# A change to a kernel

A Trainium2 kernel in raw Bass. Each change is traced through the code before it is run; then its result is given, and at the end why.

## The inputs

The reference program's inputs, by name, type and shape:

~~~text
x: float32 [4, 1024, 512]
cond_1024: float32 [4, 512]
itok_BxS_2_50255: int32 [4, 1024]
L0_cond_Wq1: float32 [512, 512]
L0_cond_bq1: float32 [512]
L0_cond_Wq2: float32 [512, 512]
L0_cond_bq2: float32 [512]
L0_cond_Wk1: float32 [512, 512]
L0_cond_bk1: float32 [512]
L0_cond_Wk2: float32 [512, 512]
L0_cond_bk2: float32 [512]
L0_cond_Wv: float32 [1024, 512]
L0_cond_bv: float32 [512]
L0_cond_alpha: float32 []
L1_cond_time_maa_k: float32 [512]
L1_cond_time_maa_r: float32 [512]
L1_cond_w_recept: float32 [512, 512]
L1_cond_w_key: float32 [16, 512, 1024]
L1_cond_w_value: float32 [16, 1024, 512]
~~~

## The kernel

This version passes the check below. Parts that the changes do not touch are left out, as marked.

~~~python
from contextlib import ExitStack
import concourse.bass as bass
from concourse import mybir
F32 = mybir.dt.float32
F32R = mybir.dt.float32r
I32 = mybir.dt.int32
U32 = mybir.dt.uint32
ACT = mybir.ActivationFunctionType
ALU = mybir.AluOpType
AX = mybir.AxisListType
P = 128
HASH_PRIME = 5099
MIN_CAPACITY = 4
def build(nc, A):
    B, S, D = A["x"].shape
    E, _, F = A["w_key"].shape
    N = B * S
    CAP = max(MIN_CAPACITY, N // E)
    DC = D // P
    J = S // P
    JH = J // 2
    SH = S // 2
    FC = F // P
    CT = CAP // P
    NT = B * J
    SCALE = 1.0 / float(D) ** 0.5
    RAW = 4
# ... lines 28 to 35 left out
    x_v = A["x"].rearrange("b (p j) d -> b p (j d)", p=P)
    out_v = A["out"].rearrange("b (p j) d -> b p (j d)", p=P)
    wkey_v = A["w_key"].rearrange("e (c p) f -> e p c f", p=P)
    wval_v = A["w_value"].rearrange("e (k p) d -> e p k d", p=P)
    with ExitStack() as ctx:
        def sem(name):
            return ctx.enter_context(nc.semaphore(name))
        def alloc(stack):
            return lambda name, shape, dt: stack.enter_context(nc.sbuf_tensor(name, shape, dt))
        sb = alloc(ctx)
        ident = sb("ident", [P, P], F32)
        mean_w = sb("mean_w", [P, P], F32)
        mk_row = sb("mk_row", [P, D], F32)
        mr_row = sb("mr_row", [P, D], F32)
        scat_idx = sb("scat_idx", [P, NT], I32)
        gath_idx = sb("gath_idx", [P, NT], I32)
        idx_now = sb("idx_now", [P, J], I32)
        dx = sb("dx", [P, D], F32)
        with ExitStack() as room:
            row_t = alloc(room)("row_t", [P, CT, D], F32)
        xk = sb("xk", [P, 2, D], F32)
# ... lines 57 to 63 stand in the diff
        with ExitStack() as room:
            sbs = alloc(room)
            wq_raw = sbs("wq_raw", [P, DC, D], F32)
            wk_raw = sbs("wk_raw", [P, DC, D], F32)
            wv2_raw = sbs("wv2_raw", [P, DC, D], F32)
            wqT_hi = sbs("wqT_hi", [P, DC, D], F32R)
            wqT_lo = sbs("wqT_lo", [P, DC, D], F32R)
            wkT_hi = sbs("wkT_hi", [P, DC, D], F32R)
            wkT_lo = sbs("wkT_lo", [P, DC, D], F32R)
            tok = sbs("tok", [P, NT], I32)
            e_int = sbs("e_int", [P, NT], I32)
            e_f = sbs("e_f", [P, NT], F32)
            own_i = sbs("own_i", [P, NT], I32)
            own_f = sbs("own_f", [P, NT], F32)
            onehot = sbs("onehot", [P, B, J, E], F32)
            rank = sbs("rank", [P, B, J, E], F32)
            tot = sbs("tot", [P, B, E], F32)
            earlier = sbs("earlier", [P, B, E], F32)
            pos = sbs("pos", [P, NT], F32)
            keep = sbs("keep", [P, NT], F32)
            slot = sbs("slot", [P, NT], F32)
            diff = sbs("diff", [P, NT], F32)
        x1 = sb("x1", [P, NT * D], F32)
        with ExitStack() as room:
            sba = alloc(room)
            x_in = sba("x_in", [P, JH, D], F32)
            m_hi = sba("m_hi", [P, DC, D], F32R)
            m_lo = sba("m_lo", [P, DC, D], F32R)
            wv_hi = sba("wv_hi", [P, DC, D], F32R)
            wv_lo = sba("wv_lo", [P, DC, D], F32R)
            xT_hi = sba("xT_hi", [P, DC, S], F32R)
            xT_lo = sba("xT_lo", [P, DC, S], F32R)
            z_hi = sba("z_hi", [P, DC, SH], F32R)
            z_lo = sba("z_lo", [P, DC, SH], F32R)
            prob = sba("prob", [P, S], F32)
            prob_t = sba("prob_t", [P, S], F32)
            pT_hi = sba("pT_hi", [P, J, P], F32R)
            pT_lo = sba("pT_lo", [P, J, P], F32R)
            with ExitStack() as inner:
                sbs = alloc(inner)
                wv1_raw = sbs("wv1_raw", [P, DC, D], F32)
# ... lines 105 to 114 stand in the diff
            v_hi = sba("v_hi", [P, J, D], F32R)
            v_lo = sba("v_lo", [P, J, D], F32R)
        with ExitStack() as room:
            alloc(room)("below", [P, (RAW + 2 * UNITS) * 2 * D - 2 * D], F32)
            xr_early = alloc(room)("xr_early", [P, 2, D], F32)
        with ExitStack() as room:
            sbm = alloc(room)
            w_raw = sbm("w_raw", [P, RAW, 2 * D], F32)
            wu_hi = sbm("wu_hi", [P, UNITS, 2 * D], F32R)
            wu_lo = sbm("wu_lo", [P, UNITS, 2 * D], F32R)
            with ExitStack() as inner:
                sbf = alloc(inner)
                xrT_hi = sbf("xrT_hi", [P, 2, D], F32R)
                xrT_lo = sbf("xrT_lo", [P, 2, D], F32R)
            with ExitStack() as inner:
                wr_raw = alloc(inner)("wr_raw", [P, DC, D], F32)
            xe_hi = sbm("xe_hi", [P, DC, CAP], F32R)
            xe_lo = sbm("xe_lo", [P, DC, CAP], F32R)
            h_hi = sbm("h_hi", [P, FC, CAP], F32R)
            h_lo = sbm("h_lo", [P, FC, CAP], F32R)
            xrow = sbm("xrow", [P, CT, D], F32)
            with ExitStack() as inner:
                xr = alloc(inner)("xr", [P, 2, D], F32)
            relu = sbm("relu", [P, 2, CAP], F32)
            hsq = sbm("hsq", [P, 2, CAP], F32)
            y_out = sbm("y_out", [P, CT, D], F32)
            wrT_hi = sbm("wrT_hi", [P, DC, D], F32R)
            wrT_lo = sbm("wrT_lo", [P, DC, D], F32R)
            gate_early = sbm("gate_early", [P, 3, D], F32)
        with ExitStack() as room:
            sbf = alloc(room)
            y_got = sbf("y_got", [P, J, D], F32)
            res = sbf("res", [P, RES, D], F32)
            gate = sbf("gate", [P, J, D], F32)
        ps = ctx.enter_context(nc.psum_tensor("ps", [P, 8, 512], F32))
        score_ps = ps[:, 0:2, :].rearrange("p a n -> p (a n)")
        row_ps = ps[:, 5, :]
# ... lines 152 to 170 stand in the diff
        tr_done, tr_hi, tr_lo = sem("tr_done"), sem("tr_hi"), sem("tr_lo")
        p_blocks, p_act, p_dve, p_hi, p_lo = (sem(n) for n in ("p_blocks", "p_act", "p_dve", "p_hi", "p_lo"))
        out_done, out_hi, out_free = sem("out_done"), sem("out_hi"), sem("out_free")
        s_done, max_done, exp_done = sem("s_done"), sem("max_done"), sem("exp_done")
        row_done, row_ok, x1_ok = sem("row_done"), sem("row_ok"), sem("x1_ok")
        shift_out, shift_in = sem("shift_out"), sem("shift_in")
        scattered = [sem(f"scattered{i}") for i in range(2)]
        t_done, t_hi, t_lo = sem("t_done"), sem("t_hi"), sem("t_lo")
        r_blocks, r_act, r_dve = sem("r_blocks"), sem("r_act"), sem("r_dve")
        v_used, w_hi, w_lo = sem("v_used"), sem("w_hi"), sem("w_lo")
        h_done, relu_ok, h_hi_ok, h_lo_ok = sem("h_done"), sem("relu_ok"), sem("h_hi_ok"), sem("h_lo_ok")
        y_done, y_copied = sem("y_done"), sem("y_copied")
        y_stored = [sem(f"y_stored{i}") for i in range(CT)]
        xr_ok, g_t_done, g_t_hi, g_t_lo = sem("xr_ok"), sem("g_t_done"), sem("g_t_hi"), sem("g_t_lo")
        g_done, gate_ok, res_ok = sem("g_done"), sem("gate_ok"), sem("res_ok")
        y_here = [sem(f"y_here{i}") for i in range(J)]
        stored = [sem(f"stored{i}") for i in range(RES)]
        settled = sem("settled")
        dve_chain, pool_chain = sem("dve_chain"), sem("pool_chain")
# ... lines 190 to 196 stand in the diff
            return OUT0 + 24 * b + k
        def PV(b, i):
            return OUT(b, 12 + i if i < 3 else 16 + i)
        def HI(b, k):
            return HI0 + 16 * b + k
        def W(e, u):
            return UNITS * e + u
        def MT(e, g):
            return DC + 2 * e + g
        def half(p):
            return 1 - p
        def query(i):
            return (i + JH) % J
        POOL_SCALES = (3, 7)
        def block_move(a, c):
            return (ps[32 * c:32 * c + 32, 2:4, :].rearrange("p g (k a n) -> p (g k) a n", a=4, n=32)[:, :, a, :],
                    prob_t[32 * a:32 * a + 32, :].rearrange("p (k c n) -> p k c n", c=4, n=32)[:, :, c, :])
        def row_move(a, c):
            return (ps[32 * c:32 * c + 32, 0:2, :].rearrange("p g (k t a n) -> p (g k) t a n", t=CT, a=4, n=32)
                    [:, :, :, a, :],
                    row_t[32 * a:32 * a + 32, :, :].rearrange("p t (k c n) -> p k t c n", c=4, n=32)[:, :, :, c, :])
        EARLY = 3
        def gate_tile(b, k):
            return k if not isinstance(b, int) or b else (1, 2, 3, 0, 4, 5, 6, 7)[k]
        def pool_scales(k):
            return k in POOL_SCALES
        def scaled_at(b, k):
            mine = [i for i in range(J) if pool_scales(i) == pool_scales(k)]
            return len(mine) * b + mine.index(k) + 1
        def gate_at(b, k):
            return gate_early[:, k, :] if isinstance(b, int) and b == 0 and k < EARLY else gate[:, k, :]
        def tile(b, j):
            return x1[:, bass.ds((b * J + j) * D, D)]
        def batch_of(view, b):
            return view[b] if isinstance(b, int) else view[bass.ds(b, 1)].rearrange("a p n -> (a p) n")
        block = ctx.enter_context(nc.Block())
# ... lines 233 to 241 stand in the diff
                sp.wait_ge(tr_done, after + 1)
                sp.dma_start(x_in_flat, batch_of(x_v, b)[:, h * JH * D:(h + 1) * JH * D]).then_inc(ld_x, 16)
            def load_residual(b):
                sp.dma_start(x1[:, bass.ds(b * J * D, J * D)], batch_of(x_v, b)).then_inc(ld_x1, 16)
            def load_row(b):
                sp.dma_start(b_row[:], crow_dram[bass.ds(b, 1), :].partition_broadcast(P)).then_inc(ld_brow, 16)
            load_half(0, 1, TR(0, 3))
            sp.dma_start(wv2_raw[:], A["Wv"][D:2 * D, :].rearrange("(c p) e -> p c e", p=P)).then_inc(ld_wv2, 16)
            sp.wait_ge(crow_ok, 1)
            sp.dma_start(crow_dram, crow4[:]).then_inc(crow_stored, 16)
            load_half(1, 0, TR(0, 7))
            sp.wait_ge(wv_lo_ok, 1)
            load_residual(0)
            sp.wait_ge(crow_stored, 16)
            load_row(0)
            sp.wait_ge(consts_ok, 1)
            sp.dma_start(xk_dram[0:N, :].rearrange("(p r) d -> p r d", p=P),
                         dx[:].unsqueeze(1).broadcast_to((P, N // P, D))).then_inc(zeroed, 16)
            def batch_loads(b, last):
                load_half(b, 1, TR(b, 3))
                if not last:
                    load_half(b + 1, 0, TR(b, 7))
                sp.wait_ge(ld_x1, 16 * b)
                if last:
                    sp.wait_ge(index_ok, 1)
                load_residual(b)
                sp.wait_ge(x1_ok, J * b)
                load_row(b)
            with sp.Fori(1, B - 1) as b:
                batch_loads(b, False)
            batch_loads(B - 1, True)
            def load_unit(e, u):
                if u < KU:
                    src = wkey_v[bass.ds(e, 1), :, :, u * CAP:(u + 1) * CAP].rearrange("a p c f -> (a p) c f")
                    dst = w_raw[:, u % RAW, :].rearrange("p (c f) -> p c f", c=DC)
                else:
                    v = 2 * (u - KU)
                    src = wval_v[bass.ds(e, 1), :, v:v + 2, :].rearrange("a p k d -> (a p) k d")
                    dst = w_raw[:, u % RAW, :].rearrange("p (k d) -> p k d", k=2)
                sp.dma_start(dst, src).then_inc(ld_raw[u % RAW], 16)
            def load_rows(e):
                sp.dma_start(xrow[:], xk_dram[bass.ds(e * CAP, CAP), :].rearrange("(t p) d -> p t d", p=P)
                             ).then_inc(ld_xrow, 16)
            sp.wait_ge(out_done, OUT(B - 1, 18) + 1)
            for u in range(RAW):
                load_unit(0, u)
            sp.wait_ge(s_done, B * J)
            sp.dma_start(wr_raw[:], A["w_recept"].rearrange("(c p) d -> p c d", p=P)).then_inc(ld_wr, 16)
            for q in scattered:
                sp.wait_ge(q, 16 * NT // 2)
            load_rows(0)
            def load_before(b):
                sp.dma_start(x_before[:], batch_of(shift_dram[:, 0:P, :], b)).then_inc(ld_before, 16)
            load_before(0)
            def expert_loads(e, first, last):
                if not last:
                    sp.wait_ge(*((t_done, MT(0, 1) + 1) if first else (r_blocks, e)))
                    load_rows(e + 1)
                for u in range(RAW if first else 0, UNITS):
                    sp.wait_ge(w_lo, W(e, u) - RAW + 1)
                    load_unit(e, u)
            expert_loads(0, True, False)
            with sp.Fori(1, E - 1) as e:
                expert_loads(e, False, False)
            expert_loads(E - 1, False, True)
            def batch_results(b, ahead):
                for k in range(J):
                    j = gate_tile(b, k)
                    sp.wait_ge(res_ok, b * J + k + 1)
                    sp.dma_start(batch_of(out_v, b)[:, j * D:(j + 1) * D], res[:, k % RES, :]
                                 ).then_inc(stored[k % RES], 16)
                    if k == JH and ahead:
                        sp.wait_ge(xr_ok, (b + 1) * J + 1)
                        load_before(b + 2)
            sp.wait_ge(xr_ok, EARLY + 1)
            load_before(1)
            batch_results(0, True)
            with sp.Fori(1, B - 2) as b:
                batch_results(b, True)
            for b in range(B - 2, B):
                batch_results(b, False)
            for q in stored:
                sp.wait_ge(q, 16 * NT // RES)
        @block.scalar
        def _(act):
            def hi(out, in_, done, bias=0.0, scale=1.0, func=ACT.Copy):
                nc.scalar.activation(out, in_, func, bias=bias, scale=scale).then_inc(done, 1)
# ... lines 329 to 343 stand in the diff
                h = half(p)
                for c in range(DC):
# ... lines 346 to 362 stand in the diff
                if j == J - 1:
                    op.then_inc(p_act, 1)
            def batch(b, first):
                if not first:
# ... lines 367 to 373 stand in the diff
                    nc.scalar.activation(wv_hi[:].rearrange("p c n -> p (c n)"),
                                         wv2_raw[:].rearrange("p c n -> p (c n)"), ACT.Copy).then_inc(wv_hi_ok, 1)
                for i in range(J):
                    act.wait_ge(max_done, b * J + i + 1)
                    nc.scalar.activation(prob[:], score_ps, ACT.Exp, bias=neg_max[:, i:i + 1],
                                         accum_out=row_sum[:, i:i + 1]).then_inc(exp_done, 1)
                    if not (first and i == 0):
                        act.wait_ge(p_lo, 2 * (b * J + i))
                    act.wait_ge(p_blocks, b * J + i + 1)
                    if i == 0:
                        for j in range(J):
                            p_move(j)
                            act.wait_ge(out_done, OUT(b, DC + j) + 1)
                            if j == 0:
                                act.wait_ge(vsum_step, (2 * J - 1) * b)
                                if first:
                                    act.wait_ge(crow_stored, 16)
                            hi(v_hi[:, j, :], out_bank(OUT0 + DC + j), out_hi)
                    else:
                        for j in range(J):
                            p_move(j)
                        act.wait_ge(out_done, PV(b, i - 1) + 1)
                    act.wait_ge(p_act, b * J + i + 1)
                    act.wait_ge(p_dve, b * J + i + 1)
                    for g in range(2):
                        hi(pT_hi[:, JH * g:JH * (g + 1), :].rearrange("p a n -> p (a n)"), p_bank(g), p_hi)
# ... lines 400 to 404 left out
            def unit_split(e, u, first):
# ... lines 406 to 415 left out
                hi(wu_hi[:, u, :], w_raw[:, u % RAW, :], w_hi)
            def row_moves(e):
                act.wait_ge(r_blocks, e)
                act.wait_ge(t_lo, MT(e, 0))
                for a in range(4):
                    op = nc.scalar.activation(*row_move(a, 3), ACT.Copy)
                op.then_inc(r_act, 1)
            def rows_split(e, first):
# ... lines 424 to 426 left out
                for g in range(2):
                    if first:
                        act.wait_ge(t_done, MT(e, g) + 1)
                    hi(xe_hi[:, 2 * g:2 * g + 2, :].rearrange("p a n -> p (a n)"), ps[:, g, :], t_hi)
            def copy_y_half(e, t):
                act.wait_ge(y_done, CT * e + t + 1)
                act.wait_ge(y_stored[t], 16 * e)
                nc.scalar.activation(y_out[:, t, :], ps[:, 6 + t, :], ACT.Copy).then_inc(y_copied, 1)
# ... lines 435 to 437 left out
            def hidden(e, first):
                for f in range(FC):
# ... lines 440 to 442 left out
                    nc.scalar.activation(relu[:, f % 2, :], ps[:, 2 + f % 4, 0:CAP], ACT.Relu).then_inc(relu_ok, 1)
# ... lines 444 to 447 left out
            def gate_split(n, k, first):
# ... lines 449 to 451 left out
                hi(xrT_hi[:, k % 2, :], ps[:, k % 2, :], g_t_hi)
            def sigmoid(b, k, first):
# ... lines 454 to 457 left out
                nc.scalar.activation(gate_at(b, k), ps[:, 6 + k % 2, :], ACT.Sigmoid).then_inc(gate_ok, 1)
# ... lines 459 to 461 left out
            for g in range(DC):
                act.wait_ge(t_done, g + 1)
                hi(wrT_hi[:, g, :], ps[:, g % 2, :], t_hi)
# ... lines 465 to 495 left out
                        sigmoid(b - 1, J - 1, first)
            gates(1, True)
            with act.Fori(2, B) as b:
                gates(b, False)
            sigmoid(B - 1, J - 1, False)
        @block.vector
        def _(dve):
            chain = [0]
            def link(op):
                chain[0] += 1
                op.then_inc(dve_chain, 1)
                dve.wait_ge(dve_chain, chain[0])
            tt, ts, stt = nc.vector.tensor_tensor, nc.vector.tensor_scalar, nc.vector.scalar_tensor_tensor
            def lo(out, in_, hi_part, done):
                tt(out, in_, hi_part.bitcast(F32), ALU.subtract).then_inc(done, 1)
            for k in range(2 * DC):
                dve.wait_ge(tr_hi, k + 1)
                lo((wqT_lo, wkT_lo)[k // DC][:, k % DC, :], tr_bank(k), (wqT_hi, wkT_hi)[k // DC][:, k % DC, :], tr_lo)
            def x_split(b, p):
                h = half(p)
                for c in range(DC):
                    dve.wait_ge(tr_hi, TR(b, DC * p + c) + 1)
# ... lines 518 to 559 stand in the diff
                rank_f = rank[:].rearrange("p b j e -> p (b j e)")
                link(tt(rank_f, rank_f, onehot[:].rearrange("p b j e -> p (b j e)"), ALU.mult))
                link(nc.vector.tensor_reduce(pos[:], rank[:].rearrange("p b j e -> p (b j) e"), AX.X, ALU.add))
                link(ts(keep[:], pos[:], float(CAP), None, ALU.is_lt))
                link(stt(slot[:], e_f[:], float(CAP), pos[:], ALU.mult, ALU.add))
                dve.wait_ge(own_ok, 1)
                link(nc.vector.tensor_copy(own_f[:], own_i[:]))
                link(tt(diff[:], slot[:], own_f[:], ALU.subtract))
                link(tt(diff[:], diff[:], keep[:], ALU.mult))
                link(tt(scat_idx[:], diff[:], own_f[:], ALU.add))
                link(ts(diff[:], slot[:], float(-N), None, ALU.add))
                link(tt(diff[:], diff[:], keep[:], ALU.mult))
                ts(gath_idx[:], diff[:], float(N), None, ALU.add).then_inc(index_ok, 1)
            def pv_evacuate(b, i):
                dve.wait_ge(out_done, PV(b, i) + 1)
                dve.wait_ge(ld_x1, 16 * (b + 1))
                dve.wait_ge(inv_ok, b * J + i + 1)
                row = tile(b, query(i))
                stt(row, out_bank(PV(0, i)), row_inv[:, i:i + 1], row, ALU.mult, ALU.add
                    ).then_inc(out_free, 1)
# ... lines 580 to 586 stand in the diff
                if j == J - 1:
                    op.then_inc(p_dve, 1)
            def batch(b, first):
                if not first:
                    x_split(b, 0)
                    pv_evacuate(b - 1, J - 1)
# ... lines 593 to 598 stand in the diff
                for i in range(J):
                    dve.wait_ge(s_done, b * J + i + 1)
                    nc.vector.tensor_reduce(neg_max[:, i:i + 1], score_ps, AX.X, ALU.max, negate=True
                                            ).then_inc(max_done, 1)
                    dve.wait_ge(exp_done, b * J + i + 1)
                    if not (first and i == 0):
                        dve.wait_ge(p_act, b * J + i)
                    nc.vector.transpose(prob_t[:], prob[:]).then_inc(p_blocks, 1)
                    nc.vector.reciprocal(row_inv[:, i:i + 1], row_sum[:, i:i + 1]).then_inc(inv_ok, 1)
                    dve.wait_ge(p_blocks, b * J + i + 1)
                    for j in range(J):
                        p_move(j)
                        if i == 0:
                            dve.wait_ge(out_hi, HI(b, DC + j) + 1)
                            lo(v_lo[:, j, :], out_bank(OUT0 + DC + j), v_hi[:, j, :], out_free)
                    if i:
                        pv_evacuate(b, i - 1)
                    for g in range(2):
                        dve.wait_ge(p_hi, 2 * (b * J + i) + g + 1)
                        lo(pT_lo[:, JH * g:JH * (g + 1), :].rearrange("p a n -> p (a n)"), p_bank(g),
                           pT_hi[:, JH * g:JH * (g + 1), :].rearrange("p a n -> p (a n)"), p_lo)
                    if i == 3:
                        dve.wait_ge(row_done, b + 1)
                        dve.wait_ge(ld_brow, 16 * (b + 1))
                        tt(b_row[:], row_ps, b_row[:], ALU.add).then_inc(row_ok, 1)
# ... lines 624 to 645 left out
            def rows_split(e):
                for g in range(2):
                    dve.wait_ge(t_hi, MT(e, g) + 1)
                    lo(xe_lo[:, 2 * g:2 * g + 2, :].rearrange("p a n -> p (a n)"), ps[:, g, :],
                       xe_hi[:, 2 * g:2 * g + 2, :].rearrange("p a n -> p (a n)"), t_lo)
            def shifted_rows(b, k, rows):
# ... lines 652 to 656 left out
                tt(row, before, tile(b, j), ALU.subtract).then_inc(xr_sub, 1)
                dve.wait_ge(xr_sub, n + 1)
                tt(row, row, mr_row[:], ALU.mult).then_inc(xr_mul, 1)
                dve.wait_ge(xr_mul, n + 1)
                tt(row, row, tile(b, j), ALU.add).then_inc(xr_ok, 1)
            def gate_split(n, k):
                dve.wait_ge(g_t_hi, n + 1)
                lo(xrT_lo[:, k % 2, :], ps[:, k % 2, :], xrT_hi[:, k % 2, :], g_t_lo)
# ... lines 665 to 669 left out
            for g in range(DC):
                dve.wait_ge(t_hi, g + 1)
                lo(wrT_lo[:, g, :], ps[:, g % 2, :], wrT_hi[:, g, :], t_lo)
# ... lines 673 to 697 left out
            def scale_y(b, k):
# ... lines 699 to 701 left out
                tt(y_got[:, j, :], y_got[:, j, :], gate_at(b, k), ALU.mult).then_inc(scaled, 1)
# ... lines 703 to 732 left out
        def _(pool):
            chain = [0]
            def link(op):
                chain[0] += 1
                op.then_inc(pool_chain, 1)
                pool.wait_ge(pool_chain, chain[0])
            def settle():
                pool.sem_inc(settled, 1)
            tt = nc.gpsimd.tensor_tensor
            link(nc.gpsimd.memset(ident[:], 0.0))
            link(nc.gpsimd.affine_select(out=ident[:], in_=ident[:], compare_op=ALU.not_equal, fill=1.0, base=0,
                                         pattern=[[-1, P]], channel_multiplier=1))
            link(nc.gpsimd.memset(upper[:], 1.0))
            link(nc.gpsimd.affine_select(out=upper[:], in_=upper[:], compare_op=ALU.is_gt, fill=0.0, base=0,
                                         pattern=[[1, P]], channel_multiplier=-1))
            link(nc.gpsimd.memset(ones[:], 1.0))
            link(nc.gpsimd.memset(dx[:], 0.0))
            nc.gpsimd.memset(mean_w[:], -1.0 / S).then_inc(consts_ok, 1)
            nc.gpsimd.iota(own_i[:].rearrange("p (b j) -> p b j", b=B), [[S, B], [1, J]], base=N,
                           channel_multiplier=J).then_inc(own_ok, 1)
            pool.dma_start(shift_dram[:, 0, :], A["cond"]).then_inc(cond_rows, 16)
# ... lines 754 to 757 left out
            def x1_tile(b, i):
                pool.wait_ge(out_free, PV(b, i) + 1)
# ... lines 760 to 762 left out
                tt(row, row, b_row[:], ALU.add).then_inc(x1_ok, 1)
                pool.wait_ge(x1_ok, b * J + i + 1)
            def xk_tile(b, k, j, before):
                step = 3 * (b * J + k)
                settle()
                tt(dx[:], before, tile(b, j), ALU.subtract).then_inc(xk_step, 1)
                pool.wait_ge(xk_step, step + 1)
                tt(dx[:], dx[:], mk_row[:], ALU.mult).then_inc(xk_step, 1)
# ... lines 771 to 773 left out
                tt(xk[:, k % 2, :], dx[:], tile(b, j), ALU.add).then_inc(xk_step, 1)
# ... lines 775 to 779 left out
            def batch(b, first):
# ... lines 781 to 789 left out
                pool.wait_ge(out_free, OUT(b, DC) + 1)
                tt(dx[:], v_hi[:, 0, :].bitcast(F32), v_lo[:, 0, :].bitcast(F32), ALU.add).then_inc(vsum_step, 1)
                for k in range(1, steps):
                    j = (k + 1) // 2
                    if k % 2:
                        pool.wait_ge(out_free, OUT(b, DC + j) + 1)
                    pool.wait_ge(vsum_step, steps * b + k)
                    tt(dx[:], dx[:], (v_hi, v_lo)[(k + 1) % 2][:, j, :].bitcast(F32), ALU.add).then_inc(vsum_step, 1)
# ... lines 798 to 816 left out
            def hidden(e, first):
                for f in range(FC):
                    n = FC * e + f
                    pool.wait_ge(relu_ok, n + 1)
                    tt(hsq[:, f % 2, :], relu[:, f % 2, :], relu[:, f % 2, :], ALU.mult).then_inc(hsq_ok, 1)
                    pool.wait_ge(hsq_ok, n + 1)
                    pool.wait_ge(h_hi_ok, n + 1)
                    tt(h_lo[:, f, :], hsq[:, f % 2, :], h_hi[:, f, :].bitcast(F32), ALU.subtract
# ... lines 825 to 852 left out
            def batch_results(b, first, last):
                for k in range(J):
                    n, j = b * J + k, gate_tile(b, k)
                    pool.wait_ge(y_here[j], 16 * (b + 1))
                    if pool_scales(k):
                        pool.wait_ge(gate_ok, n + 1)
                        tt(y_got[:, j, :], y_got[:, j, :], gate_at(b, k), ALU.mult).then_inc(scaled_pool, 1)
# ... lines 860 to 862 left out
                    if not (first and k < RES):
                        pool.wait_ge(stored[k % RES], 16 * (b * (J // RES) + k // RES))
                    settle()
                    tt(res[:, k % RES, :], y_got[:, j, :], tile(b, j), ALU.add).then_inc(res_ok, 1)
                    if not last:
                        settle()
                        nc.gpsimd.tensor_copy(idx_now[:, j:j + 1], gath_idx[:, bass.ds((b + 1) * J + j, 1)]
                                              ).then_inc(idx_copied, 1)
                        pool.wait_ge(idx_copied, B + 1 + n + 1)
                        pool.wait_ge(res_ok, n + 1)
                        settle()
                        gather(j)
            batch_results(0, True, False)
            with pool.Fori(1, B - 1) as b:
                batch_results(b, False, False)
            batch_results(B - 1, False, True)
        @block.tensor
        def _(pe):
            def mm3(out, l_hi, l_lo, r_hi, r_lo, start, stop):
                nc.tensor.matmul(out, l_hi, r_hi, start=start, stop=False)
                nc.tensor.matmul(out, l_hi, r_lo, start=False, stop=False)
# ... lines 884 to 893 stand in the diff
                                             raw[:, c, (k % DC) * P:(k % DC + 1) * P], ident[:])
                op.then_inc(tr_done, 1)
            def transpose_x(b, p, first):
                pe.wait_ge(ld_x, 16 * (2 * b + p + 1))
                for c in range(DC):
# ... lines 899 to 917 stand in the diff
                for c in range(DC):
# ... lines 919 to 941 stand in the diff
                for t in range(DC):
                    pe.wait_ge(out_free, OUT(b, k0 + t) - 1)
                    for c in range(DC):
                        op = mm3(out_bank(OUT0 + k0 + t), m_hi[:, c, t * P:(t + 1) * P], m_lo[:, c, t * P:(t + 1) * P],
                                 xT_hi[:, c, h * SH:(h + 1) * SH], xT_lo[:, c, h * SH:(h + 1) * SH],
                                 c == 0, c == DC - 1)
                    op.then_inc(out_done, 1)
            def v_tiles(b):
                for j in range(J):
                    pe.wait_ge(out_free, OUT(b, DC + j) - 1)
                    for c in range(DC):
                        op = mm3(out_bank(OUT0 + DC + j), xT_hi[:, c, j * P:(j + 1) * P], xT_lo[:, c, j * P:(j + 1) * P],
                                 wv_hi[:, c, :], wv_lo[:, c, :], c == 0, c == DC - 1)
                    op.then_inc(out_done, 1)
            def scores(b, i):
                q = (i % JH) * P
                if i:
                    pe.wait_ge(exp_done, b * J + i)
                for k in range(2):
                    for c in range(DC):
                        if i % JH == 0 and k == 0:
                            pe.wait_ge(out_free, OUT(b, (15 if i else 0) + c) + 1)
                        if i == 0 and k == 0 and c == 0:
                            pe.wait_ge(tr_lo, TR(b, 2 * DC - 1) + 1)
                        op = mm3(ps[:, k, :], z_hi[:, c, q:q + P], z_lo[:, c, q:q + P],
# ... lines 967 to 969 left out
            def values(b, i):
                pe.wait_ge(out_free, PV(b, i) - 1)
                for j in range(J):
                    if j % JH == 0:
                        pe.wait_ge(p_lo, 2 * (b * J + i) + j // JH + 1)
                    if i == 0 and j == 0:
                        pe.wait_ge(out_free, OUT(b, 2 * DC + JH - 1) + 1)
                    op = mm3(out_bank(PV(0, i)), pT_hi[:, j, :], pT_lo[:, j, :], v_hi[:, j, :], v_lo[:, j, :],
                             j == 0, j == J - 1)
                op.then_inc(out_done, 1)
# ... lines 980 to 1006 left out
            for g in range(DC):
                if g >= 2:
                    pe.wait_ge(t_lo, g - 1)
                for c in range(DC):
                    op = nc.tensor.transpose(ps[:, g % 2, c * P:(c + 1) * P], wr_raw[:, c, g * P:(g + 1) * P], ident[:])
                op.then_inc(t_done, 1)
            def transpose_xr(n, k, rows, first):
# ... lines 1014 to 1016 left out
                for c in range(DC):
                    op = nc.tensor.transpose(ps[:, k % 2, c * P:(c + 1) * P], rows[:, k % 2, c * P:(c + 1) * P],
                                             ident[:])
                op.then_inc(g_t_done, 1)
            def gate_product(n, k, first):
# ... lines 1022 to 1024 left out
                for c in range(DC):
                    op = mm3(ps[:, 6 + k % 2, :], xrT_hi[:, k % 2, c * P:(c + 1) * P], xrT_lo[:, k % 2, c * P:(c + 1) * P],
                             wrT_hi[:, c, :], wrT_lo[:, c, :], c == 0, c == DC - 1)
                op.then_inc(g_done, 1)
            pe.wait_ge(out_free, PV(B - 1, J - 1) + 1)
# ... lines 1030 to 1035 left out
            def transpose_rows(e):
                pe.wait_ge(ld_xrow, 16 * (e + 1))
                pe.wait_ge(g_t_lo, EARLY)
                for g in range(2):
                    for c in range(2):
                        for t in range(CT):
                            op = nc.tensor.transpose(ps[:, g, c * CAP + t * P:c * CAP + (t + 1) * P],
                                                     xrow[:, t, (2 * g + c) * P:(2 * g + c + 1) * P], ident[:])
                    op.then_inc(t_done, 1)
            def hidden(e, first):
                for f in range(FC):
# ... lines 1047 to 1051 left out
                    for c in range(DC):
# ... lines 1053 to 1055 left out
                        op = mm3(ps[:, 2 + f % 4, 0:CAP], wu_hi[:, u, at:at + P], wu_lo[:, u, at:at + P],
                                 xe_hi[:, c, :], xe_lo[:, c, :], c == 0, c == DC - 1)
                    op.then_inc(h_done, 1)
            def expert_out_half(e, t):
                for f in range(FC):
# ... lines 1061 to 1066 left out
                    op = mm3(ps[:, 6 + t, :], h_hi[:, f, t * P:(t + 1) * P], h_lo[:, f, t * P:(t + 1) * P],
# ... lines 1068 to 1090 left out
_INS = {"x": "x", "cond": "cond_1024", "tok": "itok_BxS_2_50255", "Wq2": "L0_cond_Wq2", "bq2": "L0_cond_bq2",
        "Wk2": "L0_cond_Wk2", "Wv": "L0_cond_Wv", "bv": "L0_cond_bv", "alpha": "L0_cond_alpha",
        "mk": "L1_cond_time_maa_k", "mr": "L1_cond_time_maa_r", "w_recept": "L1_cond_w_recept",
# ... lines 1094 to 1109 left out
~~~

## The check

Each version is built for the chip and then run in the instruction-level simulator with its race detector on. The run must end, and the outputs must be finite and agree with the reference within bounds. A version can fail by a data race, a semaphore race, a deadlock, NaN or inf, wrong values, a read of memory that it has not written, or a refusal by the build. The simulator fills memory that was never written with NaN and refuses most reads of bytes that still belong to an earlier tile. The race detector takes semaphore waits and drains, with what follows from them, as order. Queue order serves between TensorE's matmuls and transposes, except in the row-tile case below; on another engine it does not order a compute instruction's write after an earlier compute instruction's read, whatever the distance. It also counts as data races, when nothing orders them, two engines on one PSUM bank and 32-partition quadrant, reads included; two matmuls from different row tiles of one tiling mode into one bank and quadrant; and two Pool instructions in which different Q7 cores both read or both write the same 16 partitions, the cores being counted from each operand's start partition. A wait on an engine's compute instruction covers its earlier compute instructions. Most reads of SBUF or PSUM bytes last written under another tensor's name are refused, padding included.

## Change 1, to the kernel above

~~~diff
--- before.py
+++ after.py
@@ -57,7 +57,7 @@
         b_row = sb("b_row", [P, D], F32)
         x_before = sb("x_before", [P, D], F32)
         alpha = sb("alpha", [P, 1], F32)
-        u_col = sb("u_col", [P, DC, 2], F32)
+        u_col = sb("u_col", [P, DC], F32)
         neg_max = sb("neg_max", [P, J], F32)
         row_sum = sb("row_sum", [P, J], F32)
         row_inv = sb("row_inv", [P, J], F32)
@@ -105,10 +105,10 @@
                 upper = sbs("upper", [P, P], F32)
                 ones = sbs("ones", [P, P], F32)
                 cond4 = sbs("cond4", [B, D], F32)
-                bq4 = sbs("bq4", [DC, P], F32)
+                bq_row = sbs("bq_row", [P, D], F32)
+                wk_bq = sbs("wk_bq", [P, DC, D], F32)
+                warm = sbs("warm", [P, 1], F32)
                 condT = sbs("condT", [P, DC, B], F32)
-                bq_hi = sbs("bq_hi", [P, DC, 2], F32R)
-                bq_lo = sbs("bq_lo", [P, DC, 2], F32R)
                 bv4 = sbs("bv4", [B, D], F32)
                 crow4 = sbs("crow4", [B, D], F32)
                 rest = sbs("rest", [P, 1], F32)
@@ -152,19 +152,20 @@
         misc_ps = ps[:, 2, :]
         counts_ps = ps[:, 3, 0:B * E]
         def tr_bank(n):
-            return ps[:, 2 + n % 3 if n < TR0 else (0, 1, 4, 5)[(n - TR0) % 4], :]
+            return ps[:, n if n < TR0 else (0, 1, 4, 5)[(n - TR0) % 4], :]
         def p_bank(g):
             return ps[:, 2 + g, :]
         def out_bank(n):
             return ps[:, 6 + n % 2, :]
-        ld_wq, ld_wk, ld_x, ld_wv2, ld_wv1 = (sem(n) for n in ("ld_wq", "ld_wk", "ld_x", "ld_wv2", "ld_wv1"))
+        ld_wqk = [sem(f"ld_wqk{i}") for i in range(4)]
+        ld_x, ld_wv2, ld_wv1 = (sem(n) for n in ("ld_x", "ld_wv2", "ld_wv1"))
         ld_tok, ld_small, ld_x1, ld_brow, ld_wr, ld_before = (
             sem(n) for n in ("ld_tok", "ld_small", "ld_x1", "ld_brow", "ld_wr", "ld_before"))
         ld_raw = [sem(f"ld_raw{i}") for i in range(RAW)]
         ld_xrow = sem("ld_xrow")
         consts_ok, own_ok, tot_ok, earlier_done, index_ok = (
             sem(n) for n in ("consts_ok", "own_ok", "tot_ok", "earlier_done", "index_ok"))
-        misc_done, misc_ok = sem("misc_done"), sem("misc_ok")
+        misc_done, misc_ok, u_ok = sem("misc_done"), sem("misc_ok"), sem("u_ok")
         mean_ok, wv_hi_ok, wv_lo_ok, crow_ok, crow_stored = (
             sem(n) for n in ("mean_ok", "wv_hi_ok", "wv_lo_ok", "crow_ok", "crow_stored"))
         zeroed, zero_row, cond_rows = sem("zeroed"), sem("zero_row"), sem("cond_rows")
@@ -190,7 +191,7 @@
         inv_ok, xr_sub, xr_mul = sem("inv_ok"), sem("xr_sub"), sem("xr_mul")
         vsum_step, xk_step, idx_copied, hsq_ok, scaled, scaled_pool = (
             sem(n) for n in ("vsum_step", "xk_step", "idx_copied", "hsq_ok", "scaled", "scaled_pool"))
-        TR0, OUT0, HI0 = 8, 6, 4
+        TR0, OUT0, HI0 = 8, 5, 4
         def TR(b, k):
             return TR0 + 2 * DC * b + k
         def OUT(b, k):
@@ -233,9 +234,20 @@
         @block.sync
         def _(sp):
             x_in_flat = x_in[:].rearrange("p j d -> p (j d)")
-            sp.dma_start(wq_raw[:], A["Wq2"].rearrange("(c p) e -> p c e", p=P)).then_inc(ld_wq, 16)
-            sp.dma_start(wk_raw[:], A["Wk2"].rearrange("(c p) e -> p c e", p=P)).then_inc(ld_wk, 16)
+            for i, sem_half in enumerate(ld_wqk):
+                raw, name, h = (wq_raw, wk_raw)[i // 2], ("Wq2", "Wk2")[i // 2], i % 2 * (D // 2)
+                sp.dma_start(raw[:, :, h:h + D // 2], A[name][:, h:h + D // 2].rearrange("(c p) e -> p c e", p=P)
+                             ).then_inc(sem_half, 16)
             sp.dma_start(x_in_flat, x_v[0][:, half(0) * JH * D:(half(0) + 1) * JH * D]).then_inc(ld_x, 16)
+            sp.dma_start(tok[:].rearrange("p (b j) -> p b j", b=B),
+                         A["tok"].rearrange("b (p j) -> p b j", p=P)).then_inc(ld_tok, 16)
+            for dst, src in ((cond4[:], A["cond"]),
+                             (alpha[:], A["alpha"].rearrange("(a d) -> a d", a=1).partition_broadcast(P)),
+                             (bq_row[:], A["bq2"].rearrange("(a d) -> a d", a=1).partition_broadcast(P)),
+                             (bv4[:], A["bv"].rearrange("(a d) -> a d", a=1).partition_broadcast(B)),
+                             (mk_row[:], A["mk"].rearrange("(a d) -> a d", a=1).partition_broadcast(P)),
+                             (mr_row[:], A["mr"].rearrange("(a d) -> a d", a=1).partition_broadcast(P))):
+                sp.dma_start(dst, src).then_inc(ld_small, 16)
             sp.dma_start(wv1_raw[:], A["Wv"][0:D, :].rearrange("(c p) e -> p c e", p=P)).then_inc(ld_wv1, 16)
             def load_half(b, p, after):
                 h = half(p)
@@ -329,15 +341,8 @@
             def tr_split(n, out):
                 act.wait_ge(tr_done, n + 1)
                 hi(out, tr_bank(n), tr_hi)
-            act.dma_start(tok[:].rearrange("p (b j) -> p b j", b=B),
-                          A["tok"].rearrange("b (p j) -> p b j", p=P)).then_inc(ld_tok, 16)
-            for dst, src in ((bq4[:], A["bq2"].rearrange("(c p) -> c p", p=P)),
-                             (cond4[:], A["cond"]),
-                             (bv4[:], A["bv"].rearrange("(a d) -> a d", a=1).partition_broadcast(B)),
-                             (alpha[:], A["alpha"].rearrange("(a d) -> a d", a=1).partition_broadcast(P)),
-                             (mk_row[:], A["mk"].rearrange("(a d) -> a d", a=1).partition_broadcast(P)),
-                             (mr_row[:], A["mr"].rearrange("(a d) -> a d", a=1).partition_broadcast(P))):
-                act.dma_start(dst, src).then_inc(ld_small, 16)
+            act.wait_ge(consts_ok, 1)
+            nc.scalar.activation(warm[:], ident[:, 0:1], ACT.Copy)
             for k in range(2 * DC):
                 tr_split(k, (wqT_hi, wkT_hi)[k // DC][:, k % DC, :])
             def x_split(b, p):
@@ -346,17 +351,13 @@
                     act.wait_ge(tr_done, TR(b, DC * p + c) + 1)
                     hi(xT_hi[:, c, h * SH:(h + 1) * SH], tr_bank(TR0 + DC * p + c), tr_hi)
             x_split(0, 0)
-            act.wait_ge(misc_done, 1)
-            for k in range(2):
-                op = nc.scalar.activation(bq_hi[:, :, k], misc_ps[:, 0:DC], ACT.Copy)
-            op.then_inc(misc_ok, 1)
             for k in range(DC):
                 act.wait_ge(out_done, k + 1)
                 hi(m_hi[:, k, :], out_bank(k), out_hi, scale=SCALE)
             def z_split(b, k0):
                 for c in range(DC):
                     act.wait_ge(out_done, OUT(b, k0 + c) + 1)
-                    hi(z_hi[:, c, :], out_bank(OUT0 + k0 + c), out_hi, bias=u_col[:, c, 0:1], func=ACT.Identity)
+                    hi(z_hi[:, c, :], out_bank(OUT0 + k0 + c), out_hi, bias=u_col[:, c:c + 1], func=ACT.Identity)
             def p_move(j):
                 out, in_ = block_move(j % 4, j // 4)
                 op = nc.scalar.activation(out, in_, ACT.Copy)
@@ -367,7 +368,7 @@
                     x_split(b, 0)
                 x_split(b, 1)
                 if first:
-                    act.wait_ge(crow_ok, 1)
+                    act.wait_ge(u_ok, 1)
                 z_split(b, 0)
                 if first:
                     act.wait_ge(ld_wv2, 16)
@@ -518,42 +519,41 @@
                     lo(xT_lo[:, c, h * SH:(h + 1) * SH], tr_bank(TR0 + DC * p + c),
                        xT_hi[:, c, h * SH:(h + 1) * SH], tr_lo)
             x_split(0, 0)
-            dve.wait_ge(misc_ok, 1)
-            for k in range(2):
-                tt(bq_lo[:, :, k], misc_ps[:, 0:DC], bq_hi[:, :, k].bitcast(F32), ALU.subtract)
-            nc.vector.tensor_copy(condT[:].rearrange("p c b -> p (c b)"), misc_ps[:, DC:DC + DC * B]
-                                  ).then_inc(misc_ok, 1)
+            def m_split(k):
+                dve.wait_ge(out_hi, k + 1)
+                stt(m_lo[:, k, :], out_bank(k), SCALE, m_hi[:, k, :].bitcast(F32), ALU.mult, ALU.subtract
+                    ).then_inc(out_free, 1)
+            m_split(0)
             dve.wait_ge(ld_small, 16 * 6)
+            for t in range(DC):
+                op = stt(wk_bq[:, t, :], wk_raw[:, t, :], SCALE, bq_row[:], ALU.mult, ALU.mult, accum_out=u_col[:, t:t + 1])
+            op.then_inc(u_ok, 1)
             dve.wait_ge(consts_ok, 1)
             link(ts(rest[:], alpha[:], -1.0, 1.0, ALU.mult, ALU.add))
             ts(mean_w[:], mean_w[:], alpha[:], None, ALU.mult).then_inc(mean_ok, 1)
+            m_split(1)
             dve.wait_ge(ld_tok, 16)
             link(ts(e_int[:], tok[:], E - 1, None, ALU.bitwise_and))
             link(ts(tok[:], e_int[:], float(HASH_PRIME % E), None, ALU.mult))
             link(ts(e_int[:], tok[:], E - 1, None, ALU.bitwise_and))
             link(nc.vector.tensor_copy(e_f[:], e_int[:]))
+            m_split(2)
             oh = onehot[:].rearrange("p b j e -> p (b j) e")
             for e in range(E):
                 op = ts(oh[:, :, e], e_f[:], float(e), None, ALU.is_equal)
             link(op)
+            m_split(3)
+            dve.wait_ge(misc_done, 1)
+            nc.vector.tensor_copy(condT[:].rearrange("p c b -> p (c b)"), misc_ps[:, 0:DC * B]).then_inc(misc_ok, 1)
             link(nc.vector.tensor_reduce(tot[:], onehot[:].rearrange("p b j e -> p b e j"), AX.X, ALU.add))
             link(nc.vector.memset(earlier[:], 0.0))
             for b in range(1, B - 1):
                 link(tt(earlier[:, b, :], earlier[:, b - 1, :], tot[:, b - 1, :], ALU.add))
             tt(earlier[:, B - 1, :], earlier[:, B - 2, :], tot[:, B - 2, :], ALU.add).then_inc(tot_ok, 1)
-            for k in range(DC):
-                dve.wait_ge(out_hi, k + 1)
-                stt(m_lo[:, k, :], out_bank(k), SCALE, m_hi[:, k, :].bitcast(F32), ALU.mult, ALU.subtract
-                    ).then_inc(out_free, 1)
-            dve.wait_ge(out_done, 5)
-            ts(u_col[:].rearrange("p c k -> p (c k)"), out_bank(4)[:, 0:2 * DC], SCALE, None, ALU.mult
-               ).then_inc(out_free, 1)
-            dve.wait_ge(out_done, 6)
-            tt(crow4[:], out_bank(5)[0:B, :], bv4[:], ALU.add).then_inc(out_free, 1)
-            dve.wait_ge(out_free, 6)
+            dve.wait_ge(out_done, OUT0)
+            tt(crow4[:], out_bank(4)[0:B, :], bv4[:], ALU.add).then_inc(out_free, 1)
+            dve.wait_ge(out_free, OUT0)
             ts(crow4[:], crow4[:], rest[0:B, :], None, ALU.mult).then_inc(crow_ok, 1)
-            dve.wait_ge(earlier_done, 1)
-            link(nc.vector.tensor_copy(rank[:, :, 0, :], counts_ps.rearrange("p (b e) -> p b e", b=B)))
             def token_slots():
                 for j in range(1, J):
                     link(tt(rank[:, :, j, :], rank[:, :, j - 1, :], onehot[:, :, j - 1, :], ALU.add))
@@ -580,7 +580,7 @@
             def z_split(b, k0, h0):
                 for c in range(DC):
                     dve.wait_ge(out_hi, HI(b, h0 + c) + 1)
-                    stt(z_lo[:, c, :], out_bank(OUT0 + k0 + c), u_col[:, c, 0:1], z_hi[:, c, :].bitcast(F32),
+                    stt(z_lo[:, c, :], out_bank(OUT0 + k0 + c), u_col[:, c:c + 1], z_hi[:, c, :].bitcast(F32),
                         ALU.add, ALU.subtract).then_inc(out_free, 1)
             def p_move(j):
                 op = nc.vector.tensor_copy(*block_move(j % 4, 2 + j // 4))
@@ -593,6 +593,8 @@
                 x_split(b, 1)
                 z_split(b, 0, 0)
                 if first:
+                    dve.wait_ge(earlier_done, 1)
+                    link(nc.vector.tensor_copy(rank[:, :, 0, :], counts_ps.rearrange("p (b e) -> p b e", b=B)))
                     dve.wait_ge(wv_hi_ok, 1)
                     lo(wv_lo[:].rearrange("p c n -> p (c n)"), wv2_raw[:].rearrange("p c n -> p (c n)"),
                        wv_hi[:].rearrange("p c n -> p (c n)"), wv_lo_ok)
@@ -884,10 +886,8 @@
                 return nc.tensor.matmul(out, l_lo, r_hi, start=False, stop=stop)
             pe.wait_ge(consts_ok, 1)
             for k in range(2 * DC):
-                if k % DC == 0:
-                    pe.wait_ge((ld_wq, ld_wk)[k // DC], 16)
-                if k >= 3:
-                    pe.wait_ge(tr_lo, k - 2)
+                if k % 2 == 0:
+                    pe.wait_ge(ld_wqk[k // 2], 16)
                 raw = (wq_raw, wk_raw)[k // DC]
                 for c in range(DC):
                     op = nc.tensor.transpose(tr_bank(k)[:, c * P:(c + 1) * P],
@@ -899,19 +899,13 @@
                     if c == 0 and p == 0 and not first:
                         pe.wait_ge(exp_done, b * J)
                         pe.wait_ge(row_ok, b)
-                    pe.wait_ge(tr_lo, TR(b, DC * p + c) - 3)
+                    pe.wait_ge(tr_lo, (1, 2, 5, 6)[c] if first and p == 0 else TR(b, DC * p + c) - 3)
                     for t in range(JH):
                         op = nc.tensor.transpose(tr_bank(TR0 + DC * p + c)[:, t * P:(t + 1) * P],
                                                  x_in[:, t, c * P:(c + 1) * P], ident[:])
                     op.then_inc(tr_done, 1)
             transpose_x(0, 0, True)
-            pe.wait_ge(ld_small, 16 * 6)
-            nc.tensor.transpose(misc_ps[:, 0:DC], bq4[:], ident[0:DC, 0:DC])
-            for c in range(DC):
-                op = nc.tensor.transpose(misc_ps[:, DC + c * B:DC + (c + 1) * B], cond4[:, c * P:(c + 1) * P],
-                                         ident[0:B, 0:B])
-            op.then_inc(misc_done, 1)
-            pe.wait_ge(tr_lo, TR0)
+            pe.wait_ge(tr_lo, 2 * DC)
             for t in range(DC):
                 if t >= 2:
                     pe.wait_ge(out_free, t - 1)
@@ -919,23 +913,21 @@
                     op = mm3(out_bank(t), wqT_hi[:, c, t * P:(t + 1) * P], wqT_lo[:, c, t * P:(t + 1) * P],
                              wkT_hi[:, c, :], wkT_lo[:, c, :], c == 0, c == DC - 1)
                 op.then_inc(out_done, 1)
+            pe.wait_ge(ld_small, 16 * 6)
+            for c in range(DC):
+                op = nc.tensor.transpose(misc_ps[:, c * B:(c + 1) * B], cond4[:, c * P:(c + 1) * P], ident[0:B, 0:B])
+            op.then_inc(misc_done, 1)
+            pe.wait_ge(misc_ok, 1)
+            pe.wait_ge(out_free, 3)
+            pe.wait_ge(ld_wv1, 16)
+            for c in range(DC):
+                op = nc.tensor.matmul(out_bank(4)[0:B, :], condT[:, c, :], wv1_raw[:, c, :],
+                                      start=(c == 0), stop=(c == DC - 1))
+            op.then_inc(out_done, 1)
             pe.wait_ge(tot_ok, 1)
             nc.tensor.matmul(counts_ps, upper[:], tot[:].rearrange("p b e -> p (b e)"), start=True, stop=False)
             nc.tensor.matmul(counts_ps, ones[:], earlier[:].rearrange("p b e -> p (b e)"), start=False, stop=True
                              ).then_inc(earlier_done, 1)
-            pe.wait_ge(misc_ok, 2)
-            pe.wait_ge(out_free, 3)
-            for t in range(DC):
-                for c in range(DC):
-                    op = mm3(out_bank(4)[:, 2 * t:2 * t + 2], wkT_hi[:, c, t * P:(t + 1) * P],
-                             wkT_lo[:, c, t * P:(t + 1) * P], bq_hi[:, c, :], bq_lo[:, c, :], c == 0, c == DC - 1)
-            op.then_inc(out_done, 1)
-            pe.wait_ge(out_free, 4)
-            pe.wait_ge(ld_wv1, 16)
-            for c in range(DC):
-                op = nc.tensor.matmul(out_bank(5)[0:B, :], condT[:, c, :], wv1_raw[:, c, :],
-                                      start=(c == 0), stop=(c == DC - 1))
-            op.then_inc(out_done, 1)
             def z_tiles(b, p):
                 k0, h = 15 if p else 0, half(p)
                 pe.wait_ge(tr_lo, TR(b, DC * (p + 1) - 1) + 1)
~~~

### Trace

1. The diff, in order.
- `u_col` becomes [P, DC].
- Inner room: `bq4`, `bq_hi`, `bq_lo` go; `bq_row`, `wk_bq`, `warm` come.
- `tr_bank(n)` for n < 8 becomes bank n. `ld_wq`/`ld_wk` become four `ld_wqk`; `u_ok` is added.
- `OUT0` goes from 6 to 5.
- SP issues four half-weight loads, then `tok` and six small loads, formerly on ACT.
- ACT gains a `warm` copy, loses the bq split, uses `u_col[:, c:c + 1]`, and waits `u_ok` instead of `crow_ok`.
- DVE: `m_split` calls are interleaved, `u_col` comes from four `stt` with `accum_out`, and the `rank` copy moves into batch 0.
- PE: new transpose waits; cond transposes, crow and counts are reordered after the m tiles; the u matmuls are removed.

2. Weight halves. `pe.wait_ge(ld_wqk[k // 2], 16)` fires at k = 0, 2, 4, 6. Tile k reads columns (k % 4)·128: k = 0, 1 lie in Wq columns 0..255 (load 0), k = 2, 3 in 256..511 (load 1), k = 4, 5 and 6, 7 likewise in Wk. D = 512 follows from the bank-wide tiles and DC = 4. Every read half is awaited, each on its own semaphore.

3. Are the eight unguarded transposes safe? They take banks 0..7 once each, all first uses. Then x tiles n = 8..11 take banks 0, 1, 4, 5, with waits `(1, 2, 5, 6)[c]`. Bank 0 was released by k = 0 (`tr_lo` 1), bank 1 by k = 1 (2), bank 4 by k = 4 (5), bank 5 by k = 5 (6). DVE's `lo` follows ACT's `hi` through `tr_hi`, so both readers are finished. For p = 1 the wait is 8+4+c−3 = 9+c, the release of tile 8+c in the same bank. Closed.

4. m tiles use banks 6, 7, 6, 7. `pe.wait_ge(tr_lo, 2 * DC)` is 8, so k = 6, 7 are drained, and so are banks 2 and 3 for `misc_ps` and `counts_ps`. m tile 2 waits `out_free` 1, tile 3 waits 2; `m_split(0)` and `m_split(1)` supply them.

5. Deadlock around the new order? DVE: x_split(0,0), m_split(0), `ld_small` 96, u, `consts_ok`, m_split(1), `ld_tok`, m_split(2), onehot, m_split(3), `misc_done`, condT, tot. None of the loads needs DVE. PE after tile 3 (needing m_split(1)) does the cond transposes, raising `misc_done`; DVE answers with `misc_ok` 1, the only increment left, and PE waits 1. PE then waits `out_free` 3 for bank 6 (m tile 2), runs crow, raising `out_done` to 5, and waits `tot_ok`. DVE's tot sequence precedes its `out_done` 5 wait. No cycle.

6. OUT0 = 5. `out_free` is 4 after the m splits and 5 after crow's add; `dve.wait_ge(out_free, OUT0)` then covers crow4's read-after-write. First z tile: index 5, bank 7, wait OUT(0,0)−1 = 4, the release of m tile 3. Second: index 6, bank 6, wait 5, after DVE's read of crow. The batch stride is 24, even, so `out_bank(OUT0 + k)` keeps parity with OUT(b, k) in every batch; k runs 0..23 and both sides use OUT0. `out_hi` still counts four m tiles, so HI0 = 4 stands.

7. Is u the same value? Earlier, `wkT[:, c, d]` held Wk[d, 128c+p], and the product summed over c and p with bq. Now `wk_raw[:, t, :]` is Wk[128t+p, e], times SCALE, times bq[e], summed along e into `u_col[:, t]`. The same sum, provided `accum_out` adds the output, as an accumulator does in the ordinary case; the builder's definition is not printed. Both tensor inputs start at partition 0 in SBUF, so the quadrant hazard described under the Trainium skill's "VectorE: DVE Perf Modes" does not arise. All types are fp32.

8. Are its inputs ready? `wk_raw`: DVE has awaited `tr_hi` 8, behind which stand ACT's `tr_done` 8 and PE's four load waits. `bq_row`: six small loads at 16 each, wait 96, all landed. `tok` has its own `ld_tok`.

9. `u_col` readers. ACT waits `u_ok` before z_split; the increment on the last `stt` covers the earlier three. DVE's z_split reads `u_col` on the engine that wrote it, and that skill page warns the drain does not make this safe. There `dve.wait_ge(out_hi, HI(b, h0 + c) + 1)` needs ACT's z activation, which follows `u_ok`; the order is transitive.

10. Inner-room space. With J = 8: 8 KiB wv1_raw, 1 upper/ones, 2 cond4, 2 bq_row, 8 wk_bq, small warm and condT, 2 bv4, 2 crow4: about 25 KiB. `v_hi` + `v_lo` over the same base take 32 KiB, so the room's peak does not grow.

11. Do v writes overtake inner readers? `wk_bq` spans 13..21 KiB, under both v_hi and v_lo. ACT waited `u_ok` before writing v_hi. DVE's v_lo follows `out_hi` from ACT, hence also `u_ok`. `warm` (ACT, no increment) lies under v_lo; ACT's later `out_hi` covers it. `upper`/`ones` are now read after crow, but counts precedes v tiles on PE, and ACT waits `out_done` for those. `crow4`, `rest`: `act.wait_ge(crow_stored, 16)` remains. `warm` reads `ident` after `consts_ok`.

12. `wk_raw` lies under x1. `load_residual(0)` waits `wv_lo_ok`, a DVE increment after the `stt` reads. Closed.

13. Moved `rank` copy from bank 3: DVE waits `earlier_done`, then reads. The next writers there are ACT p_moves into banks 2 and 3, after `p_blocks` 1, which DVE raises later. condT's read of bank 2 is ordered the same way. Concurrent PE work is in banks 6 and 7 and the transpose banks 0, 1, 4, 5. `rank` itself sits high in the x1 area, beside the operands guarded by `index_ok` for the last batch; batch 0's residual covers only the first 16 KiB.

14. The total on `ld_small` remains 96.

15. No fault was found. The riskiest new access is DVE's own read of `u_col` after an accumulator write, closed by `dve.wait_ge(out_hi, HI(b, h0 + c) + 1)` through ACT's `u_ok`. What remains is the unprinted meaning of `accum_out` on this operation. The forecast is a pass.

Verdict before the run: it passes the check (chance of passing: 85 in 100).

### Result

The version passed the check.

## Why change 1 passed

A near version failed with a data race:

~~~text
RaceCondition: Single-core race (core 0)
WRITE(wk_bq) without proper synchronization with prior op WRITE(wk_bq) which is DVE instruction #14, but this WRITE is only synchronized with DVE instructions through #8.
Prior Instruction I-1363 : DVE TensorScalarPtr wait:S[ld_small]>=96 out=[dt.float32@wk_bq_set:[[512, 128], [1, 512]], dt.float32@u_col_set:[[4, 128], [1, 1]]] in=[dt.float32@wk_raw_set:[[2048, 128], [1, 512]], 0.044194173824159216, dt.float32@bq_row_set:[[512, 128], [1, 512]]] op0=AluOpType.mult reverse0=False op1=AluOpType.mult reverse1=False apply_transpose=False is_tensor_scalar_addr=False is_scalar_tensor_tensor=True is_tensor_tensor_scan=False negate_second_output=False 
[cut]
~~~

From that version to this one:

~~~diff
--- before.py
+++ after.py
@@ -107,5 +107,5 @@
                 cond4 = sbs("cond4", [B, D], F32)
                 bq_row = sbs("bq_row", [P, D], F32)
-                wk_bq = sbs("wk_bq", [P, D], F32)
+                wk_bq = sbs("wk_bq", [P, DC, D], F32)
                 warm = sbs("warm", [P, 1], F32)
                 condT = sbs("condT", [P, DC, B], F32)
@@ -527,5 +527,5 @@
             dve.wait_ge(ld_small, 16 * 6)
             for t in range(DC):
-                op = stt(wk_bq[:], wk_raw[:, t, :], SCALE, bq_row[:], ALU.mult, ALU.mult, accum_out=u_col[:, t:t + 1])
+                op = stt(wk_bq[:, t, :], wk_raw[:, t, :], SCALE, bq_row[:], ALU.mult, ALU.mult, accum_out=u_col[:, t:t + 1])
             op.then_inc(u_ok, 1)
             dve.wait_ge(consts_ok, 1)
~~~

The place that broke most easily is the scratch output of the four `stt` calls that form `u_col`. They run back to back on DVE with no semaphore between them. In the near version all four wrote `wk_bq[:]`, one [P, D] tile. Its message reports a write of `wk_bq` against an earlier write of `wk_bq`, I-1363, a DVE instruction whose output pattern begins `[512, 128]` (step, count), the later write being synchronized only "through #8". The rule, from that message: the detector does not take DVE queue order as ordering two writes of the same bytes.

Here `wk_bq = sbs("wk_bq", [P, DC, D], F32)` gives each t its own slice, through `stt(wk_bq[:, t, :], ...`. The accumulator outputs `u_col[:, t:t + 1]` were already disjoint. No two of the four calls now share a written byte, and `op.then_inc(u_ok, 1)` on the last one covers the earlier three for ACT.

The larger tile also has to fit under what follows. `wk_bq` is DC·D·4 bytes = 8 KiB per partition, inside the area later taken by `v_hi` and `v_lo`, whose writes come after `u_ok`.

The trace in hindsight. The forecast was right, but the deciding place was passed by: step 7 names the output only through `u_col[:, t]`, and step 11 treats `wk_bq` only as space, so no step asks whether the four writes of `wk_bq` overlap. Step 9's "the increment on the last `stt` covers the earlier three" orders ACT's reads, not the four writes among themselves. Step 15 names the `u_col` read as riskiest; the near run puts the risk at `wk_bq`.

Step 13 is incomplete: it names only ACT's p_moves as the next writers of banks 2 and 3, while DVE's own `p_move` writes there too, after its wait on `p_blocks`. Step 10's sum holds: 8+1+2+2+8+2+2 = 25 KiB, against 32 KiB. On step 7's open doubt about `accum_out`, the pass agrees with a sum in the simulator, as far as the check's bounds can tell; on the chip it is not run.

To carry over. When a loop of back-to-back DVE instructions is added for an accumulator output, check that the discarded main output also has its own bytes each time, or a wait between the writes.
